# Relational graph layer with normalised gathered rows, basis weights and residual scatter-add

A Trainium2 kernel in raw Bass, and a series of changes to it. Each change is traced through the code, then its result is given.

The edges fill 196 tiles of 128 (`TILES`; 49 groups of four, 14 type parts of 14 tiles), and four bases make a 512-column product. VectorE builds one-hot rows from which TensorE counts degrees in PSUM and later looks them up per edge, while GpSimd gathers each tile's destination rows of `x` into `rows`. ScalarE takes mean and squares of the gathered rows and a ReLU, TensorE turns and multiplies them by the bases, and VectorE and ScalarE combine the four terms with per-edge coefficients. TensorE then sums messages of equal source inside a tile and across neighbouring tiles, and GpSimd adds the result into `out`, which the sync queue has filled with `x`. Every engine runs its own unrolled queue; counting semaphores with explicit `wait_ge` lines order all reuse of rings, PSUM banks and rows.

## The inputs

The reference program's inputs, by name, type and shape:

~~~text
x: float32 [100000, 128]
src: int32 [25000]
dst: int32 [25000]
edge_type_50: int32 [25000]
L0_gnn_bases: float32 [4, 128, 128]
L0_gnn_comps: float32 [50, 4]
L0_gnn_alpha: float32 [50, 1]
~~~

## The kernel

This version passes the check below.

~~~python
from contextlib import ExitStack
import concourse.bass as bass
from concourse import mybir
ALU = mybir.AluOpType
ACT = mybir.ActivationFunctionType
F32 = mybir.dt.float32
F16 = mybir.dt.float16
BF16 = mybir.dt.bfloat16
I32 = mybir.dt.int32
I16 = mybir.dt.int16
P = 128
GROUP = 4
EPS = 1e-5
def padded_rows(nodes):
    return -(-(nodes + GROUP * P + 1) // P) * P
def build(nc, x, src, dst, edge_type, bases, comps, alpha, out):
    N, D = x.shape
    E = src.shape[0]
    R, B = comps.shape
    TILES = -(-E // P)
    GROUPS = TILES // GROUP
    HALF = TILES // 2
    W = GROUP * P
    assert D == P and TILES == GROUPS * GROUP and TILES == 2 * HALF and HALF <= P
    LAST_ROWS = E // P - HALF
    LAST_EDGES = E % P
    SPARE = N
    PAD_NODE = N + GROUP * P
    LO = 198
    CHUNKS = 4
    assert CHUNKS * P * LO > PAD_NODE
    ONE = 1024
    assert E + ONE < 0x7C00
    BANK = 512
    SPLITS = 3
    LEAD = 8
    FIRST_LOOK = 3
    NORM_GROUPS = 7
    NORM_AT = (0, 3, *range(NORM_GROUPS, GROUPS + 1, NORM_GROUPS))
    NORMS = len(NORM_AT) - 1
    BATCH = 7
    BATCHES = TILES // BATCH
    assert NORM_AT[-1] == GROUPS and NORM_AT[1] <= FIRST_LOOK and BATCHES * BATCH == TILES
    NT = NORM_GROUPS * GROUP
    TYPE_TILES = 14
    TYPE_PARTS = TILES // TYPE_TILES
    TW = TYPE_TILES * P
    EDGE_RING = 4
    HOT_RING = 6
    TYPE_RING = 4
    SAME_RING = 3 * BATCH
    PART_RING = 7
    ACC_RING = 6
    def look_until(step):
        return min(GROUPS, step + LEAD + 1, FIRST_LOOK + 2 * (step + 1))
    def looks_at(step, j):
        a, b = (GROUP * look_until(s) for s in (step - 1, step))
        return list(range(a + (b - a) * j // GROUP, a + (b - a) * (j + 1) // GROUP))
    SUM_STEP, SUM_RATE = 3, 5
    HIST_GATHERS, FIRST_GATHERS = 56, 128
    def gathers_until(t):
        return min(TILES, FIRST_GATHERS + t // 2)
    def sums_until(step):
        return min(TILES, GROUP * max(0, step), max(0, step - SUM_STEP + 1) * SUM_RATE)
    def same_until(step):
        return min(TILES, max(0, (step - SUM_STEP + 2) * SUM_RATE + BATCH), sums_until(step + 1) + BATCH)
    STATS_BEFORE = 14
    def types_before(g):
        return min(TYPE_PARTS, max(0, g + 1))
    def stats_until(step):
        return min(STATS_BEFORE + 2 * (step + 1), gathers_until(sums_until(step - 1)) // GROUP)
    def sums_at(step, j):
        a, b = sums_until(step - 1), sums_until(step)
        return list(range(a + (b - a) * j // GROUP, a + (b - a) * (j + 1) // GROUP))
    COPIES = 50
    COPY_ROWS = N // COPIES
    COPY_RING = 2
    assert COPIES * COPY_ROWS == N and COPIES % COPY_RING == 0
    rows16_dram = nc.dram_tensor("edge_rows", (3, TILES * P), F16, kind="Internal").ap()
    src32_dram = nc.dram_tensor("src_rows", (TILES * P,), I32, kind="Internal").ap()
    with ExitStack() as ctx:
        def sb(name, shape, dt=F32):
            return ctx.enter_context(nc.sbuf_tensor(name, shape, dt))
        def sem(name):
            return ctx.enter_context(nc.semaphore(name))
        rows = sb("rows", [P, TILES * D])
        hot_words = (CHUNKS * P + LO) // 2
        early = CHUNKS * P + 16 * P + 2 * P + HOT_RING * hot_words + TYPE_RING * TW // 2 + TW
        EARLY_TILE = TILES - -(-early // D)
        at = [EARLY_TILE * D]
        def part(size, dt=F32):
            a = rows[:, at[0]:at[0] + size]
            at[0] += size
            return a if dt == F32 else a.bitcast(dt)
        iota_i = part(CHUNKS * P, I32)
        table_i = part(6 * P, I32)[0:HALF, :].rearrange("t (k p) -> t k p", p=P)
        table_f = part(4 * P)[0:HALF, :].rearrange("t (k p) -> t k p", p=P)
        table_hi = part(4 * P, I32)[0:HALF, :].rearrange("t (k p) -> t k p", p=P)
        table_row = part(3 * P, F16)[0:HALF, :].rearrange("t (k p) -> t k p", p=P)
        hots = part(HOT_RING * hot_words, F16).rearrange("p (b n) -> p b n", b=HOT_RING)
        type_row = part(TYPE_RING * TW // 2, F16).rearrange("p (b e) -> p b e", b=TYPE_RING)
        type_hot = part(TW, BF16).rearrange("p (b e) -> p b e", b=2)
        assert at[0] <= TILES * D
        def row(t):
            return rows[:, t * D:(t + 1) * D]
        dst_i = sb("dst_i", [P, TILES], I32)
        src_f = sb("src_f", [P, TILES])
        dst_f = sb("dst_f", [P, TILES])
        split_i = sb("split_i", [P, 2, TILES], I32)
        src_hi = sb("src_hi", [P, TILES])
        dst_hi = sb("dst_hi", [P, TILES])
        lo = sb("lo", [P, 2, TILES])
        iota_h = sb("iota_h", [P, CHUNKS * P], F16)
        ident = sb("ident", [P, P])
        later = sb("later", [P, 2 * P])
        chunk_i = sb("chunk_i", [P, CHUNKS], I32)
        chunk_id = sb("chunk_id", [P, CHUNKS])
        spare_i = sb("spare_i", [P, GROUP], I32)
        spare = sb("spare", [P, TILES])
        src_less_spare = sb("src_less_spare", [P, TILES])
        comps_sb = sb("comps_sb", [R, B])
        alpha_sb = sb("alpha_sb", [R, 1])
        comps_rest = sb("comps_rest", [R, B])
        comps_split = sb("comps_split", [R, SPLITS * B], BF16)
        coef_parts = sb("coef_parts", [P, TILES, SPLITS * B])
        coef_sum = sb("coef_sum", [P, NT, B])
        coef = sb("coef", [P, TILES, B])
        bases_sb = sb("bases_sb", [D, B, D])
        table_bits = sb("table_bits", [P, CHUNKS * LO], I16)
        table = table_bits[:].bitcast(F16)
        edge_row = sb("edge_row", [P, EDGE_RING, 2, W], F16)
        turned_hot = sb("turned_hot", [P, 2, CHUNKS, 2 * W], F16)
        masked = sb("masked", [P, 4, LO])
        picked = sb("picked", [P, 2, TILES])
        picked_bits = sb("picked_bits", [P, 2, NT], F16)
        degree = sb("degree", [P, 2, NT])
        has_degree = sb("has_degree", [P, NT])
        variance = sb("variance", [P, NT])
        norm_in = sb("norm_in", [P, 2, NT])
        norm_root = sb("norm_root", [P, NT])
        norm = sb("norm", [P, 2, NT])
        scratch = sb("scratch", [P, 2, GROUP, D])
        row_sum = sb("row_sum", [P, TILES])
        less_mean = sb("less_mean", [P, TILES])
        squares = sb("squares", [P, TILES])
        h = sb("h", [P, 2, GROUP, D])
        h_turned = sb("h_turned", [P, 2, GROUP, P])
        part_sum = sb("part_sum", [P, PART_RING, D])
        src_row = sb("src_row", [P, 2, (BATCH + 1) * P], I32)
        same = sb("same", [P, SAME_RING, 2 * P])
        copies = sb("copies", [P, TILES])
        kept = sb("kept", [P, 2, BATCH])
        is_last = sb("is_last", [P, 2, BATCH])
        carried = sb("carried", [P, 2, BATCH])
        sum_scale = sb("sum_scale", [P, TILES])
        scatter_idx = sb("scatter_idx", [P, TILES], I32)
        acc = sb("acc", [P, ACC_RING, D])
        pst = ctx.enter_context(nc.psum_tensor("pst", [P, 8, BANK], F32))
        LOOK, TURNED, SUMS, PRODUCT = 0, 2, 3, 4
        HIST = PRODUCT
        padded = sem("padded")
        tables_loaded = sem("tables_loaded")
        weights_loaded = sem("weights_loaded")
        spare_filled = sem("spare_filled")
        copied = [sem(f"copied{b}") for b in range(COPY_RING)]
        iota_ready = sem("iota_ready")
        ident_cleared = sem("ident_cleared")
        ident_ready = sem("ident_ready")
        dve_step = sem("dve_step")
        table_float = sem("table_float")
        table_turned = sem("table_turned")
        row_table_ready = sem("row_table_ready")
        rows_stored = sem("rows_stored")
        idx_ready = sem("idx_ready")
        type_row_loaded = [sem(f"type_row_loaded{b}") for b in range(TYPE_RING)]
        edge_row_loaded = [sem(f"edge_row_loaded{r}") for r in range(EDGE_RING)]
        src_row_loaded = [sem(f"src_row_loaded{b}") for b in range(2)]
        hot_ready = sem("hot_ready")
        hot_used = sem("hot_used")
        split_ready = sem("split_ready")
        type_hot_ready = sem("type_hot_ready")
        coef_ps = sem("coef_ps")
        coef_kept = sem("coef_kept")
        table_ready = sem("table_ready")
        turned_hot_ready = sem("turned_hot_ready")
        look_ps = sem("look_ps")
        picked_ready = sem("picked_ready")
        row_gathered = [sem(f"row_gathered{g}") for g in range(GROUPS)]
        row_summed = sem("row_summed")
        mean_ready = sem("mean_ready")
        row_squared = sem("row_squared")
        root_in = sem("root_in")
        root_done = sem("root_done")
        norm_ready = sem("norm_ready")
        h_ready = sem("h_ready")
        h_turned_ps = sem("h_turned_ps")
        h_turned_ready = sem("h_turned_ready")
        product_ready = sem("product_ready")
        first_part = sem("first_part")
        second_part = sem("second_part")
        third_part = sem("third_part")
        message_ready = sem("message_ready")
        same_ready = sem("same_ready")
        scatter_ready = sem("scatter_ready")
        sums_ps = sem("sums_ps")
        acc_ready = sem("acc_ready")
        scattered = [sem(f"scattered{b}") for b in range(2)]
        def load_types(engine, i):
            if i >= TYPE_RING:
                engine.wait_ge(type_hot_ready, i - TYPE_RING + 1)
            engine.dma_start(type_row[0:R, i % TYPE_RING, :],
                             rows16_dram[2, i * TW:(i + 1) * TW].rearrange("(o e) -> o e", o=1)
                             .to_broadcast([R, TW])).then_inc(type_row_loaded[i % TYPE_RING], 16)
        def load_edge_row(engine, g):
            if g >= EDGE_RING:
                engine.wait_ge(turned_hot_ready, g - EDGE_RING + 1)
            engine.dma_start(edge_row[:, g % EDGE_RING, :, :],
                             rows16_dram[0:2, g * W:(g + 1) * W].rearrange("(o k) e -> o k e", o=1)
                             .to_broadcast([P, 2, W])).then_inc(edge_row_loaded[g % EDGE_RING], 16)
        def load_src_row(engine, i):
            if i >= 2:
                engine.wait_ge(same_ready, BATCH * (i - 1))
            n = min(BATCH + 1, TILES - i * BATCH) * P
            engine.dma_start(src_row[:, i % 2, 0:n],
                             src32_dram[i * BATCH * P:i * BATCH * P + n].rearrange("(o e) -> o e", o=1)
                             .to_broadcast([P, n])).then_inc(src_row_loaded[i % 2], 16)
        block = ctx.enter_context(nc.Block())
        @block.sync
        def _(sp):
            def load_table(slot, array):
                sp.dma_start(table_i[:, slot, :], array[0:HALF * P].rearrange("(t p) -> t p", p=P)) \
                    .then_inc(tables_loaded, 16)
                full = (HALF + LAST_ROWS) * P
                sp.dma_start(table_i[0:LAST_ROWS, slot + 1, :],
                             array[HALF * P:full].rearrange("(t p) -> t p", p=P)).then_inc(tables_loaded, 16)
                sp.dma_start(table_i[LAST_ROWS:LAST_ROWS + 1, slot + 1, 0:LAST_EDGES],
                             array[full:E].rearrange("(t p) -> t p", t=1)).then_inc(tables_loaded, 16)
            sp.wait_ge(padded, 3)
            load_table(0, dst)
            load_table(2, src)
            load_table(4, edge_type)
            sp.dma_start(comps_sb[:], comps).then_inc(weights_loaded, 16)
            sp.dma_start(alpha_sb[:], alpha).then_inc(weights_loaded, 16)
            sp.dma_start(bases_sb[:], bases.rearrange("b d f -> d b f")).then_inc(weights_loaded, 16)
            extra = out.shape[0] - N
            sp.dma_start(out[N:N + extra, :], x[0:extra, :]).then_inc(spare_filled, 16)
            def copy(i):
                if i >= COPY_RING:
                    sp.wait_ge(copied[i % COPY_RING], 16 * (i // COPY_RING))
                a = i * COPY_ROWS
                flat_out, flat_x = (y[a:a + COPY_ROWS, :].rearrange("r d -> (r d)") for y in (out, x))
                sp.dma_start(flat_out.rearrange("(q e) -> q e", q=32), flat_x.rearrange("(q e) -> q e", q=32)) \
                    .then_inc(copied[i % COPY_RING], 16)
            copy(0)
            sp.wait_ge(row_table_ready, 2)
            for k in range(3):
                sp.dma_start(rows16_dram[k, :].rearrange("(h t p) -> t h p", h=2, p=P),
                             table_row[:, 2 * k:2 * k + 2, :]).then_inc(rows_stored, 16)
            sp.dma_start(src32_dram.rearrange("(h t p) -> t h p", h=2, p=P), table_i[:, 2:4, :]) \
                .then_inc(rows_stored, 16)
            sp.wait_ge(rows_stored, 16 * 4)
            for i in range(TYPE_RING):
                load_types(sp, i)
            for g in range(EDGE_RING):
                load_edge_row(sp, g)
            for i in range(2):
                load_src_row(sp, i)
            for i in range(1, COPIES):
                copy(i)
            sp.wait_ge(spare_filled, 16)
            for b in range(COPY_RING):
                sp.wait_ge(copied[b], 16 * (COPIES // COPY_RING))
            for b in range(2):
                sp.wait_ge(scattered[b], 16 * HALF)
        @block.gpsimd
        def _(pool):
            pool.iota(iota_i[:], [[1, CHUNKS * P]], base=0, channel_multiplier=0).then_inc(iota_ready, 1)
            pool.iota(chunk_i[:], [[P, CHUNKS]], base=0, channel_multiplier=1).then_inc(iota_ready, 1)
            pool.iota(spare_i[:], [[P, GROUP]], base=SPARE, channel_multiplier=1).then_inc(iota_ready, 1)
            pool.memset(ident[:], 0.0).then_inc(ident_cleared, 1)
            pool.memset(later[:, 0:P], 1.0).then_inc(ident_cleared, 1)
            pool.memset(later[:, P:2 * P], 1.0 / ONE).then_inc(ident_ready, 1)
            pool.wait_ge(ident_cleared, 2)
            pool.affine_select(out=ident[:], in_=ident[:], compare_op=ALU.not_equal, fill=1.0, base=0,
                               pattern=[[-1, P]], channel_multiplier=1).then_inc(ident_ready, 1)
            pool.affine_select(out=later[:, 0:P], in_=later[:, 0:P], compare_op=ALU.is_ge, fill=0.0, base=0,
                               pattern=[[1, P]], channel_multiplier=-1).then_inc(ident_ready, 1)
            def pace(t):
                if 0 < t < HIST_GATHERS:
                    pool.wait_ge(hot_used, t * TILES // HIST_GATHERS)
            def gather(t):
                g = t // GROUP
                pace(t)
                if t == EARLY_TILE:
                    pool.wait_ge(hot_used, TILES)
                    pool.wait_ge(coef_ps, TYPE_PARTS)
                    pool.wait_ge(rows_stored, 16 * 4)
                pool.indirect_dma_start(row(t), None, x,
                                        bass.IndirectOffsetOnAxis(ap=dst_i[:, t:t + 1], axis=0)) \
                    .then_inc(row_gathered[g], 16)
            pool.wait_ge(idx_ready, 1)
            for t in range(FIRST_GATHERS):
                gather(t)
            gathered = FIRST_GATHERS
            pool.wait_ge(spare_filled, 16)
            for b in range(COPY_RING):
                pool.wait_ge(copied[b], 16 * (COPIES // COPY_RING))
            for t in range(TILES):
                for u in range(gathered, gathers_until(t)):
                    gather(u)
                gathered = gathers_until(t)
                if t % BATCH == 0:
                    pool.wait_ge(scatter_ready, t // BATCH + 1)
                if t >= 2:
                    pool.wait_ge(scattered[t % 2], 16 * (t // 2))
                pool.wait_ge(acc_ready, t + 1)
                pool.indirect_dma_start(out, bass.IndirectOffsetOnAxis(ap=scatter_idx[:, t:t + 1], axis=0),
                                        acc[:, t % ACC_RING, :], None, compute_op=ALU.add) \
                    .then_inc(scattered[t % 2], 16)
        @block.vector
        def _(dve):
            steps = [0]
            def step(ins):
                steps[0] += 1
                ins.then_inc(dve_step, 1)
                dve.wait_ge(dve_step, steps[0])
            dve.memset(table_i[:, 1, :], 0).then_inc(padded, 1)
            dve.memset(table_i[:, 3, :], PAD_NODE).then_inc(padded, 1)
            dve.memset(table_i[:, 5, :], 0).then_inc(padded, 1)
            dve.wait_ge(iota_ready, 3)
            dve.tensor_copy(iota_h[:], iota_i[:])
            dve.tensor_copy(chunk_id[:], chunk_i[:])
            step(dve.tensor_copy(spare[:].rearrange("p (q j) -> p q j", j=GROUP),
                                 spare_i[:].rearrange("p (q j) -> p q j", q=1).to_broadcast([P, GROUPS, GROUP])))
            hi_scale, hi_bias = 1.0 / LO, 0.5 / LO - 0.5
            dve.wait_ge(tables_loaded, 16 * 9)
            step(dve.tensor_copy(table_f[:], table_i[:, 0:4, :]))
            dve.nop().then_inc(table_float, 1)
            step(dve.tensor_scalar(table_hi[:], table_f[:], hi_scale, hi_bias, ALU.mult, ALU.add))
            dve.tensor_copy(table_row[:, 0:4, :], table_hi[:]).then_inc(row_table_ready, 1)
            dve.tensor_copy(table_row[:, 4:6, :], table_i[:, 4:6, :]).then_inc(row_table_ready, 1)
            dve.wait_ge(table_turned, 1)
            turned = pst[:, LOOK, 0:4 * HALF].rearrange("p (k t) -> p k t", k=4)
            dve.tensor_copy(dst_i[:].rearrange("p (k t) -> p k t", k=2), turned[:, 0:2, :]).then_inc(idx_ready, 1)
            dve.tensor_copy(dst_f[:].rearrange("p (k t) -> p k t", k=2), turned[:, 0:2, :])
            step(dve.tensor_copy(src_f[:].rearrange("p (k t) -> p k t", k=2), turned[:, 2:4, :]))
            dve.tensor_scalar(split_i[:, 0, :], dst_f[:], hi_scale, hi_bias, ALU.mult, ALU.add)
            step(dve.tensor_scalar(split_i[:, 1, :], src_f[:], hi_scale, hi_bias, ALU.mult, ALU.add))
            dve.tensor_copy(dst_hi[:], split_i[:, 0, :])
            step(dve.tensor_copy(src_hi[:], split_i[:, 1, :]))
            dve.scalar_tensor_tensor(out=lo[:, 0, :], in0=dst_hi[:], scalar=-float(LO), in1=dst_f[:],
                                     op0=ALU.mult, op1=ALU.add)
            dve.tensor_tensor(src_less_spare[:], src_f[:], spare[:], ALU.subtract)
            step(dve.scalar_tensor_tensor(out=lo[:, 1, :], in0=src_hi[:], scalar=-float(LO), in1=src_f[:],
                                          op0=ALU.mult, op1=ALU.add))
            dve.wait_ge(weights_loaded, 16 * 3)
            step(dve.tensor_scalar(comps_rest[:], comps_sb[:], alpha_sb[:, 0:1], None, ALU.mult))
            for k in range(SPLITS):
                part_k = comps_split[:, k * B:(k + 1) * B]
                step(dve.tensor_copy(part_k, comps_rest[:]))
                if k < SPLITS - 1:
                    step(dve.tensor_tensor(comps_rest[:], comps_rest[:], part_k, ALU.subtract))
            dve.nop().then_inc(split_ready, 1)
            def type_hots(i):
                dve.wait_ge(type_row_loaded[i % TYPE_RING], 16 * (i // TYPE_RING + 1))
                if i >= 2:
                    dve.wait_ge(coef_ps, i - 1)
                dve.tensor_scalar(type_hot[0:R, i % 2, :], type_row[0:R, i % TYPE_RING, :], chunk_id[0:R, 0:1], None,
                                  ALU.is_equal).then_inc(type_hot_ready, 1)
            for t in range(TILES):
                if t >= HOT_RING:
                    dve.wait_ge(hot_used, t - HOT_RING + 1)
                b = t % HOT_RING
                dve.tensor_scalar(hots[:, b, 0:CHUNKS * P], iota_h[:], src_hi[:, t:t + 1], None, ALU.is_equal)
                dve.tensor_scalar(hots[:, b, CHUNKS * P:], iota_h[:, 0:LO], lo[:, 1, t:t + 1], None,
                                  ALU.is_equal).then_inc(hot_ready, 1)
                if t % TYPE_TILES == TYPE_TILES - 1:
                    type_hots(t // TYPE_TILES)
            dve.wait_ge(hot_used, TILES)
            for c in range(CHUNKS):
                dve.tensor_scalar(table_bits[:, c * LO:(c + 1) * LO], pst[:, HIST + c, 0:LO], float(ONE), None,
                                  ALU.add).then_inc(table_ready, 1)
            def turned_hots(g):
                dve.wait_ge(edge_row_loaded[g % EDGE_RING], 16 * (g // EDGE_RING + 1))
                if g >= 2:
                    dve.wait_ge(look_ps, GROUP * (g - 1))
                hi = edge_row[:, g % EDGE_RING, :, :].rearrange("p k e -> p (k e)")
                for c in range(CHUNKS):
                    last = dve.tensor_scalar(turned_hot[:, g % 2, c, :], hi, chunk_id[:, c:c + 1], None, ALU.is_equal)
                last.then_inc(turned_hot_ready, 1)
            def pick(t):
                dve.wait_ge(look_ps, t + 1)
                for k in range(2):
                    last = dve.scalar_tensor_tensor(out=masked[:, 2 * (t % 2) + k, :], in0=iota_h[:, 0:LO],
                                                    scalar=lo[:, k, t:t + 1],
                                                    in1=pst[:, LOOK + t % 2, k * LO:(k + 1) * LO],
                                                    op0=ALU.is_equal, op1=ALU.mult, accum_out=picked[:, k, t:t + 1])
                last.then_inc(picked_ready, 1)
            def norms_in(n):
                t = slice(NORM_AT[n] * GROUP, NORM_AT[n + 1] * GROUP)
                u = slice(0, t.stop - t.start)
                bits = picked_bits[:].bitcast(I16)
                dve.wait_ge(picked_ready, t.stop)
                dve.wait_ge(row_squared, NORM_AT[n + 1])
                dve.tensor_scalar(variance[:, u], squares[:, t], 1.0 / D, EPS, ALU.mult, ALU.add)
                step(dve.tensor_copy(picked_bits[:, :, u], picked[:, :, t]))
                dve.tensor_scalar(has_degree[:, u], bits[:, 0, u], float(ONE), 1.0, ALU.subtract, ALU.min)
                step(dve.tensor_scalar(degree[:, :, u], bits[:, :, u], float(ONE), 1.0, ALU.subtract, ALU.max))
                step(dve.tensor_tensor(norm_in[:, 0, u], degree[:, 0, u], degree[:, 1, u], ALU.mult))
                dve.tensor_tensor(norm_in[:, 1, u], norm_in[:, 0, u], variance[:, u], ALU.mult).then_inc(root_in, 1)
            def norms_out(n):
                t = slice(NORM_AT[n] * GROUP, NORM_AT[n + 1] * GROUP)
                u = slice(0, t.stop - t.start)
                parts = coef_parts[:, t, :]
                if n == 0:
                    dve.wait_ge(coef_kept, TYPE_PARTS)
                step(dve.tensor_tensor(coef_sum[:, u, :], parts[:, :, 0:B], parts[:, :, B:2 * B], ALU.add))
                step(dve.tensor_tensor(coef_sum[:, u, :], coef_sum[:, u, :], parts[:, :, 2 * B:3 * B], ALU.add))
                dve.wait_ge(root_done, n + 1)
                step(dve.reciprocal(norm[:, 0, u], norm_root[:, u]))
                step(dve.tensor_tensor(norm[:, 1, u], norm[:, 0, u], has_degree[:, u], ALU.mult))
                dve.tensor_tensor(coef[:, t, :], coef_sum[:, u, :],
                                  norm[:, 1, u].rearrange("p (t o) -> p t o", o=1).to_broadcast([P, u.stop, B]),
                                  ALU.mult).then_inc(norm_ready, 1)
            def combine(pair):
                def add(t, term, before, after, to):
                    dve.wait_ge(before, t + 1)
                    dve.scalar_tensor_tensor(out=to, in0=pst[:, PRODUCT + t % 4, term * D:(term + 1) * D],
                                             scalar=coef[:, t, term:term + 1], in1=part_sum[:, t % PART_RING, :],
                                             op0=ALU.mult, op1=ALU.add).then_inc(after, 1)
                for t in pair:
                    add(t, 1, first_part, second_part, part_sum[:, t % PART_RING, :])
                for t in pair:
                    add(t, 2, second_part, third_part, part_sum[:, t % PART_RING, :])
                for t in pair:
                    add(t, 3, third_part, message_ready, row(t))
            def same_src(t):
                i, j = t // BATCH, t % BATCH
                b = i % 2
                if j == 0:
                    dve.wait_ge(src_row_loaded[b], 16 * (i // 2 + 1))
                if t >= SAME_RING:
                    dve.wait_ge(sums_ps, t - SAME_RING + 2)
                w = 2 * P if t + 1 < TILES else P
                dve.scalar_tensor_tensor(out=same[:, t % SAME_RING, 0:w], in0=src_row[:, b, j * P:j * P + w],
                                         scalar=src_f[:, t:t + 1], in1=later[:, 0:w], op0=ALU.is_equal,
                                         op1=ALU.mult, accum_out=copies[:, t:t + 1]).then_inc(same_ready, 1)
                if j == BATCH - 1:
                    scatter_small(i)
            def scatter_small(i):
                b = i % 2
                t = slice(i * BATCH, (i + 1) * BATCH)
                dve.wait_ge(same_ready, (i + 1) * BATCH)
                dve.scalar_tensor_tensor(out=kept[:, b, :], in0=copies[:, t], scalar=1.0, in1=src_less_spare[:, t],
                                         op0=ALU.is_equal, op1=ALU.mult)
                dve.tensor_scalar(is_last[:, b, :], copies[:, t], 1.5, None, ALU.is_lt)
                step(dve.tensor_scalar(carried[:, b, :], copies[:, t], 1.0, float(ONE - 1), ALU.is_gt, ALU.mult))
                dve.tensor_tensor(scatter_idx[:, t], kept[:, b, :], spare[:, t], ALU.add)
                dve.scalar_tensor_tensor(out=sum_scale[:, t], in0=carried[:, b, :], scalar=1.0, in1=is_last[:, b, :],
                                         op0=ALU.add, op1=ALU.mult).then_inc(scatter_ready, 1)
            hots_done, norms_started, norms_ended = 0, 0, 0
            for g in range(FIRST_LOOK):
                while hots_done < min(g + 2, GROUPS):
                    turned_hots(hots_done)
                    hots_done += 1
                for j in range(GROUP):
                    pick(g * GROUP + j)
            norms_in(norms_started)
            norms_started += 1
            norms_out(norms_ended)
            norms_ended += 1
            for k in range(GROUPS):
                for pair in range(0, GROUP, 2):
                    combine(range(k * GROUP + pair, k * GROUP + pair + 2))
                    for j in (pair, pair + 1):
                        for t in looks_at(k, j):
                            pick(t)
                            looked = t + 1
                    if pair == 0:
                        while hots_done < min(GROUPS, looked // GROUP + 2, look_until(k) + 1):
                            turned_hots(hots_done)
                            hots_done += 1
                        if norms_ended < norms_started:
                            norms_out(norms_ended)
                            norms_ended += 1
                    a, b = same_until(k - 1), same_until(k)
                    for t in range(a + (b - a) * pair // GROUP, a + (b - a) * (pair + 2) // GROUP):
                        same_src(t)
                if norms_started < NORMS and look_until(k) >= NORM_AT[norms_started + 1]:
                    norms_in(norms_started)
                    norms_started += 1
            for t in range(same_until(GROUPS - 1), TILES):
                same_src(t)
        @block.scalar
        def _(act):
            def stats(g):
                act.wait_ge(row_gathered[g], 16 * GROUP)
                for j in range(GROUP):
                    t = g * GROUP + j
                    last = act.activation(scratch[:, 0, j, :], row(t), ACT.Copy, accum_out=row_sum[:, t:t + 1])
                last.then_inc(row_summed, 1)
                act.wait_ge(row_summed, g + 1)
                t = slice(g * GROUP, (g + 1) * GROUP)
                act.activation(less_mean[:, t], row_sum[:, t], ACT.Copy, scale=-1.0 / D).then_inc(mean_ready, 1)
                act.wait_ge(mean_ready, g + 1)
                for j in range(GROUP):
                    t = g * GROUP + j
                    last = act.activation(scratch[:, 1, j, :], row(t), ACT.Square, bias=less_mean[:, t:t + 1],
                                          accum_out=squares[:, t:t + 1])
                last.then_inc(row_squared, 1)
            def keep_coef(i):
                act.wait_ge(coef_ps, i + 1)
                n = SPLITS * B
                act.activation(coef_parts[:, i * TYPE_TILES:(i + 1) * TYPE_TILES, :].rearrange("p t b -> p (t b)"),
                               pst[:, TURNED + i % 2, 0:TYPE_TILES * n], ACT.Copy).then_inc(coef_kept, 1)
            def root(n):
                act.wait_ge(root_in, n + 1)
                u = slice(0, (NORM_AT[n + 1] - NORM_AT[n]) * GROUP)
                act.activation(norm_root[:, u], norm_in[:, 1, u], ACT.Sqrt).then_inc(root_done, 1)
            def relu(g):
                if g >= 2:
                    act.wait_ge(h_turned_ps, g - 1)
                else:
                    act.wait_ge(row_squared, g + 1)
                for j in range(GROUP):
                    t = g * GROUP + j
                    last = act.activation(h[:, g % 2, j, :], row(t), ACT.Relu, bias=less_mean[:, t:t + 1])
                last.then_inc(h_ready, 1)
            def keep_turned(g):
                act.wait_ge(h_turned_ps, g + 1)
                if g >= 2:
                    act.wait_ge(product_ready, GROUP * (g - 1))
                act.activation(h_turned[:, g % 2, :, :].rearrange("p t e -> p (t e)"), pst[:, TURNED, :], ACT.Copy) \
                    .then_inc(h_turned_ready, 1)
            def first(t):
                if t % GROUP == 0 and t // GROUP in NORM_AT:
                    act.wait_ge(norm_ready, NORM_AT.index(t // GROUP) + 1)
                act.wait_ge(product_ready, t + 1)
                if t >= PART_RING:
                    act.wait_ge(message_ready, t - PART_RING + 1)
                act.activation(part_sum[:, t % PART_RING, :], pst[:, PRODUCT + t % 4, 0:D], ACT.Copy,
                               scale=coef[:, t, 0:1]).then_inc(first_part, 1)
            def keep_sum(t):
                if t % BATCH == 0:
                    act.wait_ge(scatter_ready, t // BATCH + 1)
                act.wait_ge(sums_ps, t + 1)
                if t >= ACC_RING:
                    u = t - ACC_RING
                    act.wait_ge(scattered[u % 2], 16 * (u // 2 + 1))
                act.activation(acc[:, t % ACC_RING, :], pst[:, SUMS, 0:D], ACT.Copy, scale=sum_scale[:, t:t + 1]) \
                    .then_inc(acc_ready, 1)
            for g in range(STATS_BEFORE):
                for i in range(types_before(g - 1), types_before(g)):
                    keep_coef(i)
                    if i + TYPE_RING < TYPE_PARTS:
                        load_types(act, i + TYPE_RING)
                stats(g)
            batch, edge, rooted = 2, EDGE_RING, 1
            root(0)
            relu(0)
            relu(1)
            keep_turned(0)
            done_stats = STATS_BEFORE
            for k in range(GROUPS):
                while edge < min(GROUPS, look_until(k) + 1):
                    load_edge_row(act, edge)
                    edge += 1
                while batch < BATCHES and (batch - 1) * BATCH <= same_until(k - 1):
                    load_src_row(act, batch)
                    batch += 1
                for j in range(GROUP):
                    first(k * GROUP + j)
                    for t in sums_at(k, j):
                        keep_sum(t)
                    if j == 0 and k + 1 < GROUPS:
                        keep_turned(k + 1)
                        if rooted < NORMS and look_until(k - 1) >= NORM_AT[rooted + 1]:
                            root(rooted)
                            rooted += 1
                    if j == 1 and k + 2 < GROUPS:
                        relu(k + 2)
                for g in range(done_stats, stats_until(k)):
                    stats(g)
                done_stats = stats_until(k)
            for t in range(sums_until(GROUPS - 1), TILES):
                keep_sum(t)
        @block.tensor
        def _(pe):
            pe.wait_ge(ident_ready, 3)
            pe.wait_ge(table_float, 1)
            for k in range(4):
                last = pe.transpose(pst[:, LOOK, k * HALF:(k + 1) * HALF], table_f[:, k, :], ident[0:HALF, 0:HALF])
            last.then_inc(table_turned, 1)
            def turn_types(i):
                if i == 0:
                    pe.wait_ge(split_ready, 1)
                pe.wait_ge(type_hot_ready, i + 1)
                if i >= 2:
                    pe.wait_ge(coef_kept, i - 1)
                n = SPLITS * B
                for j in range(TYPE_TILES):
                    last = pe.matmul(pst[:, TURNED + i % 2, j * n:(j + 1) * n], type_hot[0:R, i % 2, j * P:(j + 1) * P],
                                     comps_split[:], start=True, stop=True)
                last.then_inc(coef_ps, 1)
            for t in range(TILES):
                b = t % HOT_RING
                pe.wait_ge(hot_ready, t + 1)
                for c in range(CHUNKS):
                    last = pe.matmul(pst[:, HIST + c, 0:LO], hots[:, b, c * P:(c + 1) * P], hots[:, b, CHUNKS * P:],
                                     start=(t == 0), stop=(t == TILES - 1))
                last.then_inc(hot_used, 1)
                if t % TYPE_TILES == TYPE_TILES - 1:
                    turn_types(t // TYPE_TILES)
            def look(t):
                g, j = t // GROUP, t % GROUP
                if j == 0:
                    pe.wait_ge(turned_hot_ready, g + 1)
                if t >= 2:
                    pe.wait_ge(picked_ready, t - 1)
                for k in range(2):
                    for c in range(CHUNKS):
                        last = pe.matmul(pst[:, LOOK + t % 2, k * LO:(k + 1) * LO],
                                         turned_hot[:, g % 2, c, k * W + j * P:k * W + (j + 1) * P],
                                         table[:, c * LO:(c + 1) * LO], start=(c == 0), stop=(c == CHUNKS - 1))
                last.then_inc(look_ps, 1)
            def turn(g):
                pe.wait_ge(h_ready, g + 1)
                if g >= 1:
                    pe.wait_ge(h_turned_ready, g)
                for j in range(GROUP):
                    last = pe.transpose(pst[:, TURNED, j * P:(j + 1) * P], h[:, g % 2, j, :], ident[:])
                last.then_inc(h_turned_ps, 1)
            def multiply(t):
                g, j = t // GROUP, t % GROUP
                if j == 0:
                    pe.wait_ge(h_turned_ready, g + 1)
                if t >= 4:
                    pe.wait_ge(message_ready, t - 3)
                pe.matmul(pst[:, PRODUCT + t % 4, :], h_turned[:, g % 2, j, :], bases_sb[:].rearrange("d b f -> d (b f)"),
                          start=True, stop=True).then_inc(product_ready, 1)
            def add_same(t):
                pe.wait_ge(same_ready, t + 1)
                pe.wait_ge(message_ready, t + 1)
                if t >= 1:
                    pe.wait_ge(acc_ready, t)
                last = pe.matmul(pst[:, SUMS, 0:D], same[:, t % SAME_RING, 0:P], row(t), start=True, stop=(t == 0))
                if t >= 1:
                    last = pe.matmul(pst[:, SUMS, 0:D], same[:, (t - 1) % SAME_RING, P:2 * P],
                                     acc[:, (t - 1) % ACC_RING, :], start=False, stop=True)
                last.then_inc(sums_ps, 1)
            pe.wait_ge(table_ready, CHUNKS)
            for t in range(FIRST_LOOK * GROUP):
                look(t)
            pe.wait_ge(coef_kept, TYPE_PARTS)
            pe.wait_ge(weights_loaded, 16 * 3)
            turn(0)
            for k in range(GROUPS):
                if k + 1 < GROUPS:
                    turn(k + 1)
                for j in range(GROUP):
                    multiply(k * GROUP + j)
                    todo = sums_at(k, j)
                    for t in todo[:1]:
                        add_same(t)
                    for t in looks_at(k, j):
                        look(t)
                    for t in todo[1:]:
                        add_same(t)
            for t in range(sums_until(GROUPS - 1), TILES):
                add_same(t)
_INS = ['x', 'src', 'dst', 'edge_type_50', 'L0_gnn_bases', 'L0_gnn_comps', 'L0_gnn_alpha']
def kernel(**inputs):
    import numpy as _np
    import concourse.bacc as _bacc
    from concourse import mybir as _mybir
    from concourse.bass_utils import run_bass_kernel_spmd as _run
    nc = _bacc.Bacc("TRN2", target_bir_lowering=False, num_devices=1)
    arrays, args = {}, []
    for name in _INS:
        a = _np.ascontiguousarray(inputs[name])
        arrays[f"in_{name}_dram"] = a
        args.append(nc.dram_tensor(f"in_{name}_dram", a.shape, _mybir.dt.from_np(a.dtype), kind="ExternalInput").ap())
    nodes, width = inputs["x"].shape
    args.append(nc.dram_tensor("out_dram", (padded_rows(nodes), width), _mybir.dt.float32,
                               kind="ExternalOutput").ap())
    build(nc, *args)
    r = _run(nc, [arrays], core_ids=[0])
    return r.results[0]["out_dram"][:nodes]
~~~

## The check

Each version is built for the chip and then run in the instruction-level simulator with its race detector on. The run must end, and the outputs must be finite and agree with the reference within bounds. A version can fail by a data race (a PSUM bank conflict among them), a semaphore race, a deadlock, NaN or inf, wrong values, a read of memory that it has not written, or a refusal by the build. The simulator fills memory that was never written with NaN and refuses most reads of bytes that still belong to an earlier tile.

## Change 1, to the kernel above

~~~diff
--- before.py
+++ after.py
@@ -57,9 +57,9 @@
         a, b = (GROUP * look_until(s) for s in (step - 1, step))
         return list(range(a + (b - a) * j // GROUP, a + (b - a) * (j + 1) // GROUP))
     SUM_STEP, SUM_RATE = 3, 5
-    HIST_GATHERS, FIRST_GATHERS = 56, 128
+    HIST_GATHERS, FIRST_GATHERS = 56, 116
     def gathers_until(t):
-        return min(TILES, FIRST_GATHERS + t // 2)
+        return min(TILES, FIRST_GATHERS + 3 * t // 5)
     def sums_until(step):
         return min(TILES, GROUP * max(0, step), max(0, step - SUM_STEP + 1) * SUM_RATE)
     def same_until(step):
@@ -155,6 +155,7 @@
         sum_scale = sb("sum_scale", [P, TILES])
         scatter_idx = sb("scatter_idx", [P, TILES], I32)
         acc = sb("acc", [P, ACC_RING, D])
+        beat = sb("beat", [P, 40])
         pst = ctx.enter_context(nc.psum_tensor("pst", [P, 8, BANK], F32))
         LOOK, TURNED, SUMS, PRODUCT = 0, 2, 3, 4
         HIST = PRODUCT
@@ -288,6 +289,9 @@
             def pace(t):
                 if 0 < t < HIST_GATHERS:
                     pool.wait_ge(hot_used, t * TILES // HIST_GATHERS)
+                elif HIST_GATHERS <= t < FIRST_GATHERS:
+                    for _ in range(3):
+                        pool.memset(beat[:], 0.0)
             def gather(t):
                 g = t // GROUP
                 pace(t)
~~~

The change issues 116 gathers first instead of 128, steepens `gathers_until` to three fifths per tile, and has `pace` clear a new 40-column `beat` three times before each gather from 56 to 115. Two things are to be checked: whether back-to-back `memset` writes of `beat` are ordered as the race detector requires, and whether `beat` fits in the SBUF that the other buffers leave.

`pool.memset(beat[:], 0.0)` stands under `for _ in range(3):` and carries no `then_inc`. For `t` 56 three of them follow one another on the Pool queue, each writing all 40 columns of all 128 partitions. The waits Pool has passed by then are on `ident_cleared`, `idx_ready` and `hot_used`, and no `beat` write raises any of those. The Trainium skill's page GPSIMD Engine Reference states that a Pool instruction's completion releases only what waits on its semaphore and does not hold back the next Pool instruction. The second clear therefore writes `beat` while nothing shows that the first has ended: an unordered write after write, which the race detector refuses. On a chip no value would suffer, since each core works through its own 16 partitions in order and both clears store zero.

`beat` takes 40 * 4 = 160 bytes. The other buffers sum to 212,212 of about 212,800 usable bytes at 196 tiles; rounding each up to 32 bytes adds 428, leaving about 190 by this count. The build goes through, and the run reaches the unordered pair.

Verdict: it fails with a data race.

Result: the version failed with a data race.

~~~text
RaceCondition: Single-core race (core 0)
WRITE(beat) without proper synchronization with prior op WRITE(beat) which is Pool instruction #70, but this WRITE is only synchronized with Pool instructions through #13.
Prior Instruction I-422 :  PL Memset out=[dt.float32@beat_set:[[40, 128], [1, 40]]] mode=Const constant=0 
Current Instruction I-423 :  PL Memset out=[dt.float32@beat_set:[[40, 128], [1, 40]]] mode=Const constant=0 
~~~

## Change 2, to the kernel above

~~~diff
--- before.py
+++ after.py
@@ -57,9 +57,9 @@
         a, b = (GROUP * look_until(s) for s in (step - 1, step))
         return list(range(a + (b - a) * j // GROUP, a + (b - a) * (j + 1) // GROUP))
     SUM_STEP, SUM_RATE = 3, 5
-    HIST_GATHERS, FIRST_GATHERS = 56, 128
+    HIST_GATHERS, FIRST_GATHERS = 56, 116
     def gathers_until(t):
-        return min(TILES, FIRST_GATHERS + t // 2)
+        return min(TILES, FIRST_GATHERS + 3 * t // 5)
     def sums_until(step):
         return min(TILES, GROUP * max(0, step), max(0, step - SUM_STEP + 1) * SUM_RATE)
     def same_until(step):
@@ -155,6 +155,7 @@
         sum_scale = sb("sum_scale", [P, TILES])
         scatter_idx = sb("scatter_idx", [P, TILES], I32)
         acc = sb("acc", [P, ACC_RING, D])
+        beat = sb("beat", [P, 2 * D])
         pst = ctx.enter_context(nc.psum_tensor("pst", [P, 8, BANK], F32))
         LOOK, TURNED, SUMS, PRODUCT = 0, 2, 3, 4
         HIST = PRODUCT
@@ -285,9 +286,12 @@
                                pattern=[[-1, P]], channel_multiplier=1).then_inc(ident_ready, 1)
             pool.affine_select(out=later[:, 0:P], in_=later[:, 0:P], compare_op=ALU.is_ge, fill=0.0, base=0,
                                pattern=[[1, P]], channel_multiplier=-1).then_inc(ident_ready, 1)
+            beats = [0]
             def pace(t):
                 if 0 < t < HIST_GATHERS:
                     pool.wait_ge(hot_used, t * TILES // HIST_GATHERS)
+                elif HIST_GATHERS <= t < FIRST_GATHERS:
+                    pool.memset(beat[:], 0.0)
             def gather(t):
                 g = t // GROUP
                 pace(t)
~~~

The change issues 116 gathers first instead of 128, steepens `gathers_until`, adds an unused list `beats`, and has `pace` clear a new 256-column `beat` before each gather from 56 to 115. Two things are to be checked: whether successive `memset` writes of `beat` are ordered as the race detector requires, and whether the SBUF left by the other buffers holds `beat` in every partition.

`pace` now issues `pool.memset(beat[:], 0.0)` once for each `t` from 56 to 115, with no `then_inc`. Between the clears for 56 and 57 stands only a gather, which raises `row_gathered[14]`, a semaphore that Pool never waits on; `beats = [0]` is a Python list that emits no instruction. A Pool instruction does not hold the next one back until it has completed, so these writes of one buffer are unordered. That is a fault, but one which only a run can meet.

`beat` is `[P, 2 * D]` float32: 256 * 4 = 1,024 bytes in each partition. Ahead of it `rows` takes 196 * 512 = 100,352 bytes, the other buffers with a `TILES` axis 27,440, and the fixed ones 84,420 (`same` alone 21 * 256 * 4 = 21,504). The total is 212,212. Of the 224 KiB in a partition 16 KiB are DMA-descriptor scratch, so about 212,800 bytes are usable and at most about 600 are left. `sb("beat", [P, 2 * D])` asks for more than that, so the build stops at this allocation before any race can be looked for.

Verdict: the build refuses it.

Result: the version was refused by the build.

~~~text
AssertionError: ran out of SBUF while allocating tensor beat (dt.float32[128, 256]); need 1024B, have 192B (base=229152, top=229344)
  line 690, in kernel: build(nc, *args)
  line 158, in build: beat = sb("beat", [P, 2 * D])
  line 83, in sb: return ctx.enter_context(nc.sbuf_tensor(name, shape, dt))
~~~

## Change 3, to the kernel above

~~~diff
--- before.py
+++ after.py
@@ -57,9 +57,9 @@
         a, b = (GROUP * look_until(s) for s in (step - 1, step))
         return list(range(a + (b - a) * j // GROUP, a + (b - a) * (j + 1) // GROUP))
     SUM_STEP, SUM_RATE = 3, 5
-    HIST_GATHERS, FIRST_GATHERS = 56, 128
+    HIST_GATHERS, FIRST_GATHERS = 56, 116
     def gathers_until(t):
-        return min(TILES, FIRST_GATHERS + t // 2)
+        return min(TILES, FIRST_GATHERS + 3 * t // 5)
     def sums_until(step):
         return min(TILES, GROUP * max(0, step), max(0, step - SUM_STEP + 1) * SUM_RATE)
     def same_until(step):
@@ -155,6 +155,7 @@
         sum_scale = sb("sum_scale", [P, TILES])
         scatter_idx = sb("scatter_idx", [P, TILES], I32)
         acc = sb("acc", [P, ACC_RING, D])
+        beat = sb("beat", [P, 40])
         pst = ctx.enter_context(nc.psum_tensor("pst", [P, 8, BANK], F32))
         LOOK, TURNED, SUMS, PRODUCT = 0, 2, 3, 4
         HIST = PRODUCT
@@ -288,6 +289,8 @@
             def pace(t):
                 if 0 < t < HIST_GATHERS:
                     pool.wait_ge(hot_used, t * TILES // HIST_GATHERS)
+                elif HIST_GATHERS <= t < FIRST_GATHERS:
+                    pool.memset(beat[:], 0.0)
             def gather(t):
                 g = t // GROUP
                 pace(t)
~~~

The change issues 116 gathers first instead of 128, steepens `gathers_until` to three fifths per tile, and has `pace` clear a new 40-column `beat` once before each gather from 56 to 115. Two things are to be checked: whether `gathers_until` issues every group's gathers before `stats` waiting on `row_gathered` can block the scatters, and whether successive `memset` writes of `beat` are ordered as the race detector requires.

`stats_until(step)` is capped by `gathers_until(sums_until(step - 1)) // GROUP`, so it follows the new curve. In step `k` ACT calls `stats` only after every `keep_sum` below s = `sums_until(k - 1)` has been issued. Pool issues the gathers below `gathers_until(s)` ahead of scatter s, for which it needs `acc_ready` only up to s. The wait in `stats` therefore never asks for a gather that sits behind a scatter it blocks. The curve ends at 116 + 3 * 134 // 5 = 196, all tiles. This place holds.

`pool.memset(beat[:], 0.0)` carries no `then_inc`. Between the clear for `t` 56 and the clear for `t` 57 stands one gather, raising `row_gathered[14]`, on which Pool does not wait. Its last wait is `pace(55)` on `hot_used`, a TensorE count. A Pool instruction does not hold the next one until it completes, so the clear for 57 overwrites `beat` with no proof that the clear for 56 has ended. The race detector refuses that pair. On a chip both store zero, each core in order on its own partitions, so no value would change.

Verdict: it fails with a data race.

Result: the version failed with a data race.

~~~text
RaceCondition: Single-core race (core 0)
WRITE(beat) without proper synchronization with prior op WRITE(beat) which is Pool instruction #70, but this WRITE is only synchronized with Pool instructions through #13.
Prior Instruction I-422 :  PL Memset out=[dt.float32@beat_set:[[40, 128], [1, 40]]] mode=Const constant=0 
Current Instruction I-426 :  PL Memset out=[dt.float32@beat_set:[[40, 128], [1, 40]]] mode=Const constant=0 
~~~

## Change 4, to the kernel above

~~~diff
--- before.py
+++ after.py
@@ -155,6 +155,7 @@
         sum_scale = sb("sum_scale", [P, TILES])
         scatter_idx = sb("scatter_idx", [P, TILES], I32)
         acc = sb("acc", [P, ACC_RING, D])
+        beat = sb("beat", [P, 40])
         pst = ctx.enter_context(nc.psum_tensor("pst", [P, 8, BANK], F32))
         LOOK, TURNED, SUMS, PRODUCT = 0, 2, 3, 4
         HIST = PRODUCT
@@ -172,6 +173,7 @@
         row_table_ready = sem("row_table_ready")
         rows_stored = sem("rows_stored")
         idx_ready = sem("idx_ready")
+        beat_ended = sem("beat_ended")
         type_row_loaded = [sem(f"type_row_loaded{b}") for b in range(TYPE_RING)]
         edge_row_loaded = [sem(f"edge_row_loaded{r}") for r in range(EDGE_RING)]
         src_row_loaded = [sem(f"src_row_loaded{b}") for b in range(2)]
@@ -285,9 +287,15 @@
                                pattern=[[-1, P]], channel_multiplier=1).then_inc(ident_ready, 1)
             pool.affine_select(out=later[:, 0:P], in_=later[:, 0:P], compare_op=ALU.is_ge, fill=0.0, base=0,
                                pattern=[[1, P]], channel_multiplier=-1).then_inc(ident_ready, 1)
+            beats = [0]
             def pace(t):
                 if 0 < t < HIST_GATHERS:
                     pool.wait_ge(hot_used, t * TILES // HIST_GATHERS)
+                elif HIST_GATHERS <= t < FIRST_GATHERS:
+                    for _ in range(2):
+                        beats[0] += 1
+                        pool.memset(beat[:], 0.0).then_inc(beat_ended, 1)
+                        pool.wait_ge(beat_ended, beats[0])
             def gather(t):
                 g = t // GROUP
                 pace(t)
~~~

The change has `pace` clear a new 40-column `beat` twice before each gather from 56 to 127, each `memset` incrementing a new semaphore `beat_ended` that the same queue then waits on. Two things are to be checked: whether each wait on `beat_ended` names the count its own `memset` brings, and whether `beat` fits in the SBUF left by the other buffers.

`beats[0]` is raised by one before each `pool.memset(beat[:], 0.0).then_inc(beat_ended, 1)`, and `pool.wait_ge(beat_ended, beats[0])` follows at once. Gathers 56 to 127 are 72, with two clears each, so the counts run from 1 to 144. No other line raises `beat_ended`. Clear n takes the count from n - 1 to n, and Pool stands at n until that has happened, so clear n + 1 is issued only after clear n has completed. The increment hangs on the `memset` itself and so comes with its completion. The wait needs no other engine and cannot close a circle; for `t` from 128 on `pace` emits nothing.

`beat` takes 40 * 4 = 160 bytes in a partition. At 196 tiles `rows` takes 100,352 bytes, the other buffers with a `TILES` axis 27,440 and the fixed ones 84,420, together 212,212. Of about 208 KiB usable, about 212,800 bytes, about 600 remain. Rounding each buffer up to 32 bytes costs 428, which leaves about 190 by this count. `beat` fits, and every write of it is ordered.

Verdict: it passes the check.

Result: the version passed the check.
